# A change to a kernel

A Trainium2 kernel in raw Bass. Each change is traced through the code before it is run; then its result is given, and at the end why.

## The inputs

The reference program's inputs, by name, type and shape:

~~~text
x: float32 [32, 512, 512]
ctx_1024: float32 [32, 512, 512]
itok_SxS2_0_2016: int32 [512, 512]
L0_xattn_igate_w: float32 [8, 1536]
L0_xattn_igate_b: float32 [8]
L0_xattn_fgate_w: float32 [8, 1536]
L0_xattn_fgate_b: float32 [8]
L0_xattn_rpe: float32 [2017, 512]
L0_xattn_ln_w: float32 [512]
L0_xattn_ln_b: float32 [512]
L0_ffn_base_w: float32 [512, 512]
L0_ffn_base_b: float32 [512]
L0_ffn_gate_w: float32 [10, 512]
L0_ffn_lora_A: float32 [8, 16, 512]
L0_ffn_lora_B: float32 [8, 512, 16]
~~~

## The kernel

This version passes the check below. Parts that the changes do not touch are left out, as marked.

~~~python
from contextlib import ExitStack
import concourse.bass as bass
from concourse import mybir
P = 128
F32 = mybir.dt.float32
I32 = mybir.dt.int32
U32 = mybir.dt.uint32
ALU = mybir.AluOpType
ACT = mybir.ActivationFunctionType
AX_X = mybir.AxisListType.X
BANK = 512
LN_EPS = 1e-5
NORM_EPS = 1e-6
ROUTE_SCALING = 2.0
class Stage:
    BEFORE = 3
    def __init__(self, sem, steps):
        self.sem, self.steps = sem, list(steps)
# ... lines 19 to 29 left out
    def at(self, rnd, name, back=0):
        return self.sem, self.done(rnd, name, back)
    def inc(self, name):
        return self.sem, self.step(name)
class Line:
    def __init__(self, sem, steps):
        self.sem, self.steps = sem, list(steps)
        self.number = {s: n + 1 for n, s in enumerate(self.steps)}
        self.taken = 0
    def inc(self, name):
        assert self.steps[self.taken] == name, (name, self.steps[self.taken])
        self.taken += 1
        return self.sem, 1
    def at(self, name):
        return self.sem, self.number[name]
class TwoRounds:
# ... lines 46 to 52 left out
    def at(self, rnd, name, back=0):
        return self.part(name).at(rnd, name, back)
    def inc(self, name):
        return self.part(name).inc(name)
class Round:
    def __init__(self, k, c):
        self.b, self.par, self.half = k * 2 + c, c % 2, k + c // 2
def build(nc, x, ctxt, hops, igate_w, igate_b, fgate_w, fgate_b, rpe, ln_w, ln_b,
          base_w, base_b, gate_w, lora_A, lora_B, out):
    B, S, DIM = x.shape
    NH = igate_w.shape[0]
    DH = DIM // NH
    KT = DIM // P
    ST = S // P
    E_ALL = gate_w.shape[0]
    E, RANK = lora_A.shape[0], lora_A.shape[1]
    ER = E * RANK
    HPT = P // DH
    assert HPT == 2 and ER == P and B * HPT * 2 == P and ST == 4 and KT == 4
    VG = P // B
    SEG_GROUPS = P // VG
    GROUPS = S // VG
    QUARTERS = 4
    X_BUFS = 3
    DIAG = P // QUARTERS
    BODIES = SEG_GROUPS // QUARTERS
    FG = 32
    GR = FG + NH
# ... lines 81 to 86 left out
    DECAYS = 4
# ... lines 88 to 91 left out
    with ExitStack() as ctx:
        def sem(name):
            return ctx.enter_context(nc.semaphore(name))
        psum = ctx.enter_context(nc.psum_tensor("psum", [P, 8 * BANK], F32))
        ARENA = 51900
        arena = ctx.enter_context(nc.sbuf_tensor("arena", [P, ARENA], F32))
        top = [0]
        def place(n):
            top[0] += n
            assert top[0] <= ARENA, top[0]
            return arena[:, top[0] - n:top[0]]
        def bank(n, width=BANK):
            return psum[:, n * BANK:n * BANK + width]
        ident = place(P)
        base_wT = place(KT * DIM).rearrange("p (k o) -> p k o", k=KT)
        route_wT = place(KT * (ER + E_ALL)).rearrange("p (k o) -> p k o", k=KT)
        lora_bT = place(DIM)
        gate_qT = place(KT * GR).rearrange("p (k g) -> p k g", k=KT)
        gate_cT = place(KT * GR).rearrange("p (k g) -> p k g", k=KT)
        ln_w1 = place(DIM)
        ln_b_all = place(DIM)
        base_b_all = place(DIM)
        one = place(1)
        eps_col = place(1)
        experts = place(E_ALL)
        g_b = place(1)
        after_constants = top[0]
        hopsT = place(ST * S).rearrange("p (t v) -> p t v", t=ST)
        x_group = [place(DIM) for _ in range(X_BUFS)]
        x_norm = place(DIM)
        x_stats = place(8)
# ... lines 123 to 128 stand in the diff
        after_hops_small = top[0]
        hop_out = [place(2 * VG * (S - DIAG * (QUARTERS - 1 - c))) for c in range(QUARTERS)]
        top[0] = after_hops_small
        hops_raw = place(ST * S)
        base_raw = place(KT * DIM).rearrange("p (t d) -> p t d", t=KT)
        lora_a_raw = place(DIM)
        gate_raw = place(DIM)
        lora_b_raw = place(KT * ER).rearrange("p (t e r) -> p t e r", t=KT, e=E)
        mgate_raw = place(3 * DIM)
        mgate_sum = place(DIM)
        top[0] = after_constants
        xq = [place(DIM) for _ in range(ST)]
        xq_norm = [place(DIM) for _ in range(2)]
        xq_stats = [place(16) for _ in range(2)]
        context = place(ST * DIM).rearrange("p (t d) -> p t d", t=ST)
        value_mean = [place(NH) for _ in range(2)]
        values = [place(ST * DIM).rearrange("p (t h c) -> p t h c", t=ST, h=NH) for _ in range(2)]
        qT = [place(KT * S).rearrange("p (k s) -> p k s", k=KT) for _ in range(2)]
        kT = [place(KT * S).rearrange("p (k s) -> p k s", k=KT) for _ in range(2)]
        top_pair = [place(HPT * S) for _ in range(2)]
# ... lines 149 to 162 left out
        ffn_xT = [place(DIM).rearrange("p (k s) -> p k s", k=KT) for _ in range(2)]
# ... lines 164 to 166 left out
        g_z, g_m, g_l, g_c, g_zi, g_rows, g_ctx = [place(S) for _ in range(7)]
        statT = [place(ST * GR).rearrange("p (t g) -> p t g", t=ST) for _ in range(2)]
        f_stats = place(16)
        route = place(64)
        hop_dram = [[nc.dram_tensor(f"hop_products_{s}_{c}", (NH * B, DIAG, P * s + DIAG * (c + 1)), F32).ap()
                     for c in range(QUARTERS)] for s in range(ST)]
        top_dram = nc.dram_tensor("gate_rows", (B, NH, S), F32).ap()
        hops_loaded = sem("hops_loaded")
        weights_loaded = sem("weights_loaded")
        gate_rows_zero = sem("gate_rows_zero")
        mgates_loaded = sem("mgates_loaded")
        pool_setup = sem("pool_setup")
        dve_setup = sem("dve_setup")
        pe_setup = sem("pe_setup")
        setup_evac = sem("setup_evac")
        x_group_loaded = [sem(f"x_group_loaded{i}") for i in range(X_BUFS)]
        hop_stored = [sem(f"hop_stored{c}") for c in range(QUARTERS)]
        dve_q = Stage(sem("dve_q"), ["stats", "mean", "norm"])
        pe_q = Stage(sem("pe_q"), ["turn"])
        act_q = Stage(sem("act_q"), ["ln", "rstd", "copy"])
# ... lines 187 to 207 stand in the diff
                order.append(("prod", n, v))
                if v + 2 < VG:
                    order += turn_steps(n, v + 2)
            return order
        def hop_width(n):
            s, c, k = GROUP[n]
            return P * s + DIAG * (c + 1)
        def rows_of(n):
            s, c, k = GROUP[n]
            return SEG_GROUPS * s + c * BODIES + k
        def tiles_before(n):
            return next((m for m in range(n - 1, -1, -1) if GROUP[m][0]), None)
        hop_line = [o for n in range(GROUPS) for o in hop_order(n)]
        turned_tiles = [o for o in hop_line if o[0] != "prod"]
        turned_number = {o: i for i, o in enumerate(turned_tiles)}
        def evacuated_by(step, part):
            return step[0] == "prod" or turned_number[step] % 2 == part
        def turn_bank(step):
            return bank(TURN_BANKS[turned_number[step] % len(TURN_BANKS)])
# ... lines 227 to 229 left out
        pe_h = Line(sem("pe_h"), hop_line)
# ... lines 231 to 263 left out
        act_o = Stage(sem("act_o"), [(n, p) for p in pairs for n in ("turned", "copy", "square")])
        pe_o = Stage(sem("pe_o"), [("back", p) for p in pairs])
        dve_o = Stage(sem("dve_o"), [(n, p) for p in pairs for n in ("sum", "sq_sum")] +
                      ["pos", "den", "eps", "square", "var", "last", "sum_sq", "var_all"])
# ... lines 268 to 313 left out
        x_groups = x.rearrange("b (g v) d -> g v b d", v=VG)
# ... lines 315 to 318 left out
        hop_store = [[d.rearrange("(i p) (k v) m -> i k p (v m)", p=P, v=VG) for d in ds] for ds in hop_dram]
# ... lines 320 to 323 left out
        for t in range(ST):
            jobs.append(([hops_f[:, u, t * P:(t + 1) * P] for u in range(ST)], P, P,
                         hopsT[:, t, :].bitcast(I32), 1.0, False))
        for k in range(KT):
            jobs.append(([base_raw[:, t, k * P:(k + 1) * P] for t in range(KT)], P, P, base_wT[:, k, :], 1.0, False))
        jobs.append(([lora_a_raw[:, k * P:(k + 1) * P] for k in range(KT)], P, ER, route_wT[:, :, 0:ER], 1.0, True))
        jobs.append(([gate_raw[0:E_ALL, k * P:(k + 1) * P] for k in range(KT)], E_ALL, E_ALL,
                     route_wT[:, :, ER:ER + E_ALL], 1.0, True))
        jobs.append(([lora_b_raw[:, t, :, :].rearrange("p e r -> p (e r)") for t in range(KT)], P, P,
                     lora_bT, ROUTE_SCALING, False))
        jobs.append(([mgate_raw[0:GR, k * P:(k + 1) * P] for k in range(KT)], GR, GR, gate_qT, 1.0, True))
        K_SCALE = float(DH) ** -0.5
        jobs.append(([mgate_sum[0:GR, k * P:(k + 1) * P] for k in range(KT)], GR, GR, gate_cT, 1.0 / K_SCALE, True))
        N_WEIGHTS = 16 * 9
        block = ctx.enter_context(nc.Block())
        def hops_over(engine):
            for line in (pe_h, dve_h, act_h):
                engine.wait_ge(*line.at(line.steps[-1]))
            for c in range(QUARTERS):
                engine.wait_ge(hop_stored[c], 32 * (GROUPS // QUARTERS + 1))
            engine.wait_ge(dve_q.sem, dve_q.done(GROUPS - 1, "norm"))
            engine.wait_ge(pe_q.sem, pe_q.done(GROUPS - 1, "turn"))
            engine.wait_ge(act_q.sem, act_q.done(GROUPS - 1, "copy"))
        def rounds(run):
            def body(k, c, which):
                run(Round(k, c + 2) if "n" in which else None, Round(k, c + 1) if "p" in which else None,
                    Round(k, c) if "a" in which else None, Round(k, c - 1) if "f" in which else None,
                    Round(k, c - 2) if "g" in which else None)
            return body
        def batch_loop(engine, run):
            body = rounds(run)
            body(0, -1, "np")
            body(0, 0, "npa")
            body(0, 1, "npaf")
            for c in range(2, B - 2):
                body(0, c, "npafg")
            body(0, B - 2, "pafg")
            body(0, B - 1, "afg")
            body(0, B, "fg")
            body(0, B + 1, "g")
        def hop_copy(engine, copy, line, o, part):
            n = o[1]
            s, c, k = GROUP[n]
            engine.wait_ge(*pe_h.at(o))
            if o[0] == "diag":
# ... lines 369 to 374 stand in the diff
            else:
                v = o[2]
                if v == 0:
                    engine.wait_ge(hop_stored[c], 32 * (n // QUARTERS + 1))
                i = 1 - part
                width = hop_width(n)
                lo = (i * VG + v) * width
                copy(hop_out[c][:, lo:lo + width], bank(3 + 2 * (v % 2) + i, width)).then_inc(*line.inc(o))
        @block.sync
        def _(sp):
            for c in range(QUARTERS):
                sp.sem_inc(hop_stored[c], 32)
            for i in range(2):
                sp.sem_inc(out_stored[i], 32)
            sp.dma_start(hops_raw.bitcast(I32).rearrange("p (t m) -> p t m", t=ST),
                         hops.rearrange("(t p) m -> p t m", p=P)).then_inc(hops_loaded, 16)
            sp.dma_start(base_raw, base_o).then_inc(weights_loaded, 16)
            sp.dma_start(lora_a_raw, lora_A.rearrange("e r d -> (e r) d")).then_inc(weights_loaded, 16)
            sp.dma_start(gate_raw[0:E_ALL, :], gate_w[:, :]).then_inc(weights_loaded, 16)
            for t in range(KT):
                sp.dma_start(lora_b_raw[:, t, :, :],
                             lora_B.rearrange("e (t o) r -> t o e r", t=KT)[t]).then_inc(weights_loaded, 16)
            sp.dma_start(ln_w1, ln_w.partition_broadcast(P)).then_inc(weights_loaded, 16)
            sp.dma_start(ln_b_all, ln_b.partition_broadcast(P)).then_inc(weights_loaded, 16)
            sp.wait_ge(gate_rows_zero, 2)
            for dst, src in ((mgate_raw[0:NH, :], igate_w[:, :]), (mgate_raw[FG:GR, :], fgate_w[:, :]),
                             (g_b[0:NH, :], igate_b.rearrange("(h o) -> h o", o=1)),
# ... lines 402 to 413 stand in the diff
                width = VG * hop_width(n)
                for m in (0, 1) if n == 0 else (n + 1,):
                    if m + X_BUFS < GROUPS:
                        sp.wait_ge(dve_q.sem, dve_q.done(m, "norm"))
                        load_group(m + X_BUFS)
                sp.wait_ge(*dve_h.at(("prod", n, VG - 1)))
                sp.dma_start(hop_store[s][c][1, k, :, :], hop_out[c][:, width:2 * width]).then_inc(hop_stored[c], 16)
            hops_over(sp)
            def load_context(r):
                sp.wait_ge(pe_p.sem, pe_p.done(r.b, ("c", ST - 1), 1))
                sp.wait_ge(pool_p.sem, pool_p.done(r.b, ("center", ST - 1), 1))
                sp.dma_start(context, ctx_tiles[r.b, :, :, :]).then_inc(ctx_loaded, 16)
            def load_queries(r):
                sp.wait_ge(dve_p.sem, dve_p.done(r.b, ("norm", ST - 1), 1))
                for t in tiles:
                    sp.dma_start(xq[t], x_tiles[r.b, t, :, :]).then_inc(xq_loaded[t], 16)
            def load_hop(r, p, query_tiles):
                sp.wait_ge(pe_a.sem, pe_a.done(r.b, ("score", (3 * p - 4) % UNITS), 1 if p < 2 else 0))
                for i in query_tiles:
                    for c in quarters:
                        sp.dma_start(hop_in[p % 2][c * DIAG:(c + 1) * DIAG, :,
                                                   Q_OFF[i]:Q_OFF[i] + P * i + DIAG * (c + 1)],
                                     hop_load[i][c][p, r.b, :, :, :]).then_inc(hop_loaded[p % 2], 16)
            def load_top(r, p):
                sp.wait_ge(act_a.sem, act_a.done(r.b, ("exp", (3 * p - 4) % UNITS), 1 if p < 2 else 0))
                if p == 0:
                    sp.wait_ge(top_stored, r.b * 16 + 16)
                two = slice(HPT * S * p, HPT * S * (p + 1))
                sp.dma_start(top_pair[p % 2], top_rows[r.b, two].partition_broadcast(P)).then_inc(top_loaded[p % 2], 16)
            def load_residual(r, t):
                sp.wait_ge(*dve_f.at(r.b, ("x1", (t - 2) % ST), 1 if t < 2 else 0))
                sp.dma_start(x_res[t % 2], x_tiles[r.b, t, :, :]).then_inc(xr_loaded[t % 2], 16)
            def store_out(r, t):
                tile = r.b * ST + t
                sp.wait_ge(*dve_f.at(r.b, ("out", t)))
                sp.dma_start(out_tiles[tile, :, :], out_tile[t % 2]).then_inc(out_stored[t % 2], 16)
            def run(rn, rp, ra, rf, rg):
                if rp and not ra:
                    load_context(rp)
                    load_queries(rp)
                    sp.wait_ge(dve_setup, 10)
                    sp.wait_ge(pool_setup, 4)
# ... lines 456 to 480 left out
                if rp:
# ... lines 482 to 484 left out
                    sp.wait_ge(dve_p.sem, dve_p.done(rp.b, "cmax"))
                    sp.dma_start(top_dram[rp.b, :, :], g_z[0:NH, :]).then_inc(top_stored, 16)
                    load_top(rp, 0)
                if rf:
                    store_out(rf, 1)
                if ra:
                    load_residual(ra, 0)
                if rp:
                    load_top(rp, 1)
                if rf:
                    store_out(rf, 2)
            batch_loop(sp, run)
            for i in range(2):
                sp.wait_ge(out_stored[i], 16 * (2 * B) + 32)
        @block.gpsimd
        def _(pool):
            for st in (pool_p, pool_a, pool_f):
                st.start(pool)
            nc.gpsimd.memset(ident, 0.0).then_inc(pool_setup, 1)
            pool.wait_ge(pool_setup, 1)
            nc.gpsimd.affine_select(out=ident, in_=ident, compare_op=ALU.not_equal, fill=1.0, base=0,
                                    pattern=[[-1, P]], channel_multiplier=1).then_inc(pool_setup, 1)
# ... lines 507 to 512 stand in the diff
                s, c, k = GROUP[n]
# ... lines 514 to 526 stand in the diff
                        pool.wait_ge(*pe_h.at(turn_steps(tiles_before(n), v)[-1]))
                    for t in range(s):
                        nc.gpsimd.indirect_dma_start(
                            out=rows[v][:, t, :], out_offset=None, in_=rpe[:, :],
                            in_offset=bass.IndirectOffsetOnAxis(ap=here[:, t, v:v + 1].bitcast(U32), axis=0),
                        ).then_inc(gathered[v], 16)
            hops_over(pool)
            nc.gpsimd.memset(hop_in[1], 0.0).then_inc(pool_setup, 1)
            def run(rn, rp, ra, rf, rg):
                def mask_future(r, u):
                    pool.wait_ge(act_a.sem, act_a.done(r.b, ("exp", u)))
                    d = decay[u % DECAYS]
                    if u % 3 == 1:
                        for at in (0, 3 * P):
                            last = nc.gpsimd.affine_select(out=d[:, :, at:at + P], in_=d[:, :, at:at + P],
                                                           compare_op=ALU.is_ge, fill=0.0, base=0,
                                                           pattern=[[0, HPT], [1, P]], channel_multiplier=-1)
                    else:
                        last = nc.gpsimd.affine_select(out=d[:, :, 0:P], in_=d[:, :, 0:P], compare_op=ALU.is_ge,
                                                       fill=0.0, base=0, pattern=[[0, HPT], [1, P]],
                                                       channel_multiplier=-1)
                    last.then_inc(pool_a.sem, pool_a.step(("mask", u)))
                def with_bias(r, t):
                    pool.wait_ge(*dve_f.at(r.b, ("x1", t)))
                    pool.wait_ge(*dve_f.at(r.b, ("out", (t - 2) % ST), 1 if t < 2 else 0))
                    nc.gpsimd.tensor_tensor(x1_b[t % 2], x1[t % 2], base_b_all, ALU.add).then_inc(
                        *pool_f.inc(("x1_b", t)))
                def scale(r, t):
                    pool.wait_ge(xr_loaded[t % 2], r.b * 32 + 16 * (t // 2 + 1))
                    nc.gpsimd.tensor_tensor(x_res[t % 2], x_res[t % 2], ln_b_all, ALU.add).then_inc(
                        *pool_f.inc(("x_b", t)))
                    pool.wait_ge(act_n.sem, act_n.done(r.b, "head_rs"))
                    pool.wait_ge(dve_o.sem, dve_o.done(r.b, "last"))
                    pool.wait_ge(*dve_f.at(r.b, ("x1", (t - 1) % ST), 1 if t < 1 else 0))
                    nc.gpsimd.tensor_tensor(att_w, att[r.par][:, t, :, :],
                                            head_rs[:, t, :].unsqueeze(2).to_broadcast([P, NH, DH]),
                                            ALU.mult).then_inc(*pool_f.inc(("scale", t)))
                    pool.wait_ge(*pool_f.at(r.b, ("scale", t)))
                    flat = att_w.rearrange("p h d -> p (h d)")
                    nc.gpsimd.tensor_tensor(flat, flat, ln_w1, ALU.mult).then_inc(*pool_f.inc(("weight", t)))
# ... lines 567 to 611 left out
            batch_loop(pool, run)
        @block.scalar
        def _(act):
            def rstd(stage, rnd, ln, power, dst, variance, scale=1.0):
                nc.scalar.activation(dst, variance, ACT.Ln, bias=eps_col, scale=scale).then_inc(*stage.inc(ln))
                act.wait_ge(*stage.at(rnd, ln))
                nc.scalar.activation(dst, dst, ACT.Exp, scale=-0.5).then_inc(*stage.inc(power))
            nc.scalar.preload_act_table_set("natural_log_exp_and_others")
            act_q.start(act)
            for st in (act_p, act_a, act_o, act_n, act_f):
                st.start(act)
            act.wait_ge(setup_evac, len(jobs))
            def queries(par, g):
                stats(g)
                turned(par, g)
            def stats(g):
                act.wait_ge(dve_q.sem, dve_q.done(g, "mean"))
                rstd(act_q, g, "ln", "rstd", x_stats[:, 7:8], x_stats[:, 7:8])
            def turned(par, g):
                act.wait_ge(pe_q.sem, pe_q.done(g, "turn"))
# ... lines 632 to 637 stand in the diff
                    stats(n + 1)
                for o in hop_order(n):
                    if o == ("prod", n, VG - 2) and more:
                        if n:
                            act.wait_ge(*pe_h.at(("prod", n - 1, VG - 1)))
                        turned((n + 1) % 2, n + 1)
                    if evacuated_by(o, 1):
                        hop_copy(act, nc.scalar.copy, act_h, o, 1)
                s, c, k = GROUP[n]
                act.wait_ge(*act_h.at(("prod", n, VG - 1)))
                act.dma_start(hop_store[s][c][0, k, :, :], hop_out[c][:, 0:VG * hop_width(n)]).then_inc(hop_stored[c], 16)
            hops_over(act)
            def run(rn, rp, ra, rf, rg):
                def keys(t):
                    act.wait_ge(pe_p.sem, pe_p.done(rp.b, ("c", t)))
                    if t == 0:
                        act.wait_ge(pe_a.sem, pe_a.done(rp.b, ("score", UNITS - 1), 2))
                    nc.scalar.mul(kT[rp.par][:, :, t * P:(t + 1) * P],
                                  bank(C_BANK[t]).rearrange("p (k s) -> p k s", k=KT), K_SCALE).then_inc(
                        act_p.sem, act_p.step(("c", t)))
                def queries(t):
# ... lines 659 to 661 left out
                    nc.scalar.copy(qT[rp.par][:, :, t * P:(t + 1) * P],
                                   bank(X_BANK[t]).rearrange("p (k s) -> p k s", k=KT)).then_inc(
# ... lines 664 to 668 left out
                def unit_decay(r, u):
# ... lines 670 to 675 left out
                    for e in range(HPT):
                        h = HPT * p + e
                        for j, at, width in RUNS[k]:
                            last = nc.scalar.activation(decay[u % DECAYS][:, e, at:at + width],
                                                        top_pair[p % 2][:, e * S + j * P:e * S + j * P + width],
                                                        ACT.Exp, bias=statT[r.par][:, j, h:h + 1], scale=-1.0)
                    last.then_inc(act_a.sem, act_a.step(("exp", u)))
                def pair_turned(r, p):
                    act.wait_ge(pe_a.sem, pe_a.done(r.b, ("value", 3 * p + 2)))
                    act.wait_ge(pe_o.sem, pe_o.done(r.b, ("back", (p - 1) % 4), 1 if p < 1 else 0))
                    nc.scalar.copy(attT, bank(pair_bank(p))).then_inc(act_o.sem, act_o.step(("turned", p)))
                def pair_out(r, p):
                    got = bank(pair_bank(p)).rearrange("p (t e c) -> p t e c", t=ST, e=HPT)
                    act.wait_ge(pe_o.sem, pe_o.done(r.b, ("back", p)))
                    if p == 0:
                        act.wait_ge(*pool_f.at(r.b, ("scale", ST - 1), 2))
                        act.wait_ge(dve_o.sem, dve_o.done(r.b, "last", 2))
                    nc.scalar.copy(att[r.par][:, :, HPT * p:HPT * (p + 1), :], got).then_inc(
                        act_o.sem, act_o.step(("copy", p)))
# ... lines 695 to 703 left out
                def ffn_norm(r, t):
                    act.wait_ge(*dve_f.at(r.b, ("mean", t)))
                    nc.scalar.mul(f_stats[:, 8:9], f_stats[:, 6:7], -1.0).then_inc(*act_f.inc(("minus", t)))
                    rstd(act_f, r.b, ("ln", t), ("rstd", t), f_stats[:, 7:8], f_stats[:, 7:8])
                    act.wait_ge(*act_f.at(r.b, ("rstd", t)))
                    nc.scalar.mul(f_stats[:, 8:9], f_stats[:, 8:9], f_stats[:, 7:8]).then_inc(
                        *act_f.inc(("shift", t)))
                    act.wait_ge(*act_f.at(r.b, ("shift", t)))
                    act.wait_ge(*pe_f.at(r.b, ("turn", (t - 1) % ST), 1 if t < 1 else 0))
                    nc.scalar.activation(ffn_x, x1[t % 2], ACT.Identity, bias=f_stats[:, 8:9],
                                         scale=f_stats[:, 7:8]).then_inc(*act_f.inc(("norm", t)))
                def second_weight(r, t):
                    act.wait_ge(*dve_f.at(r.b, ("top", t)))
                    nc.scalar.activation(route[:, 2:3], route[:, 8:9], ACT.Exp, bias=route[:, 9:10],
                                         scale=-1.0).then_inc(*act_f.inc(("exp", t)))
                def mix_turned(r, t):
                    act.wait_ge(*pe_f.at(r.b, ("mix", t)))
                    act.wait_ge(*pe_f.at(r.b, ("base", (t - 1) % ST), 1 if t < 1 else 0))
                    nc.scalar.copy(mixT, bank(7)[:, MIX_AT:MIX_AT + P]).then_inc(*act_f.inc(("mixT", t)))
                def ffn_turned(r, t):
                    act.wait_ge(*pe_f.at(r.b, ("turn", t)))
                    act.wait_ge(*pe_f.at(r.b, ("base", (t - 2) % ST), 1 if t < 2 else 0))
                    nc.scalar.copy(ffn_xT[t % 2].rearrange("p k s -> p (k s)"), bank(7)).then_inc(
                        *act_f.inc(("xT", t)))
                def gate_context():
                    act.wait_ge(pe_p.sem, pe_p.done(rp.b, "gates"))
                    act.wait_ge(dve_p.sem, dve_p.done(rp.b, "a", 1))
                    nc.scalar.copy(g_ctx[0:GR, :], bank(6)[2 * FG:2 * FG + GR, :]).then_inc(
# ... lines 732 to 744 left out
                def gate_columns():
# ... lines 746 to 748 left out
                    nc.scalar.copy(statT[rp.par],
# ... lines 750 to 852 left out
        def _(dve):
# ... lines 854 to 861 left out
            nc.vector.tensor_copy(hops_f, hops_raw.bitcast(I32).rearrange("p (t m) -> p t m", t=ST)).then_inc(
# ... lines 863 to 872 left out
            def diag_list(s):
                for j in quarters:
                    own = hopsT.bitcast(I32)[j * DIAG:(j + 1) * DIAG, s, s * P:(s + 1) * P].rearrange(
                        "m (c k v) -> m c k v", c=QUARTERS, v=VG)
                    for v in range(VG):
                        nc.vector.tensor_copy(diag_lists[v * DIAG:(v + 1) * DIAG, s, j:QUARTERS, :, j],
                                              own[:, j:QUARTERS, :, v]).then_inc(lists_ready, 1)
            evacuate(range(ST))
            for s in TWO_TILES[0]:
                diag_list(s)
            dve.wait_ge(weights_loaded, N_WEIGHTS)
            dve.wait_ge(mgates_loaded, 16 * 5)
            dve.wait_ge(pool_setup, 3)
            nc.vector.tensor_tensor(mgate_sum[0:GR, :], mgate_raw[0:GR, DIM:2 * DIM], mgate_raw[0:GR, 2 * DIM:3 * DIM],
                                    ALU.add).then_inc(dve_setup, 1)
            nc.vector.tensor_scalar(ln_w1, ln_w1, 1.0, None, ALU.add).then_inc(dve_setup, 1)
            nc.vector.tensor_copy(experts, experts.bitcast(I32)).then_inc(dve_setup, 1)
            evacuate(range(ST, len(jobs)))
            for s in TWO_TILES[1]:
                diag_list(s)
            def query_stats(g):
                dve.wait_ge(x_group_loaded[g % X_BUFS], g // X_BUFS * 64 + 64)
                nc.vector.bn_stats(x_stats[:, 0:6], x_group[g % X_BUFS]).then_inc(dve_q.sem, dve_q.step("stats"))
                dve.wait_ge(dve_q.sem, dve_q.done(g, "stats"))
                nc.vector.bn_aggr(x_stats[:, 6:8], x_stats[:, 0:6]).then_inc(dve_q.sem, dve_q.step("mean"))
            def query_norm(g):
                dve.wait_ge(act_q.sem, act_q.done(g, "rstd"))
                dve.wait_ge(pe_q.sem, pe_q.done(g, "turn", 1))
                nc.vector.tensor_scalar(x_norm, x_group[g % X_BUFS], x_stats[:, 6:7], x_stats[:, 7:8], ALU.subtract,
# ... lines 902 to 907 stand in the diff
                    query_stats(n + 1)
                for o in hop_order(n):
                    if o == ("prod", n, 0) and more:
                        query_norm(n + 1)
                    if evacuated_by(o, 0):
                        hop_copy(dve, nc.vector.tensor_copy, dve_h, o, 0)
            hops_over(dve)
            nc.vector.memset(g_rows, 0.0).then_inc(dve_setup, 1)
            for i in range(2):
                nc.vector.memset(values[i][:, :, :, VC], 1.0).then_inc(dve_setup, 1)
            nc.vector.memset(hop_in[0], 0.0).then_inc(dve_setup, 1)
            dve.wait_ge(dve_setup, 10)
            def run(rn, rp, ra, rf, rg):
                def stats_query(r, t):
                    st = xq_stats[t % 2]
                    dve.wait_ge(xq_loaded[t], r.b * 16 + 16)
                    nc.vector.bn_stats(st[:, 0:6], xq[t]).then_inc(dve_p.sem, dve_p.step(("stats", t)))
                    dve.wait_ge(dve_p.sem, dve_p.done(r.b, ("stats", t)))
                    nc.vector.bn_aggr(st[:, 6:8], st[:, 0:6]).then_inc(dve_p.sem, dve_p.step(("mean", t)))
                def norm_query(r, t):
# ... lines 928 to 980 left out
                def pair_sums(r, p):
                    two = slice(HPT * p, HPT * (p + 1))
                    got = bank(pair_bank(p)).rearrange("p (t e c) -> p t e c", t=ST, e=HPT)
                    dve.wait_ge(act_o.sem, act_o.done(r.b, ("square", p)))
                    nc.vector.tensor_reduce(head_sum[:, :, two], got[:, :, :, 0:VC], AX_X, ALU.add).then_inc(
                        dve_o.sem, dve_o.step(("sum", p)))
                    nc.vector.tensor_reduce(head_sq[:, :, two], att_sq, AX_X, ALU.add).then_inc(
                        dve_o.sem, dve_o.step(("sq_sum", p)))
                def head_variance(r):
# ... lines 990 to 1007 left out
                    nc.vector.tensor_scalar(total, head_sum, -1.0, None, ALU.mult).then_inc(
                        dve_o.sem, dve_o.step("last"))
                    then("last")
# ... lines 1011 to 1015 left out
                def output(r, t):
# ... lines 1017 to 1019 left out
                    nc.vector.tensor_tensor(out_tile[t % 2], bank(6), x1_b[t % 2], ALU.add).then_inc(
                        *dve_f.inc(("out", t)))
                def router(r, t):
# ... lines 1023 to 1026 left out
                    top8, where8, which = route[:, 8:16], route[:, 16:24].bitcast(U32), route[:, 24:26]
# ... lines 1028 to 1031 left out
                    nc.vector.max(top8, scores).then_inc(*dve_f.inc(("top", t)))
                    then("top")
                    nc.vector.max_index(where8, top8, scores).then_inc(*dve_f.inc(("where", t)))
                    then("where")
                    nc.vector.tensor_reduce(which, where8[:, 0:2].unsqueeze(2), AX_X, ALU.max).then_inc(
                        *dve_f.inc(("which", t)))
                    then("which")
                    dve.wait_ge(*act_f.at(r.b, ("exp", t)))
                    nc.vector.tensor_scalar(second, experts[:, 0:E], which[:, 1:2], gap, ALU.is_equal,
                                            ALU.mult).then_inc(*dve_f.inc(("second", t)))
                    then("second")
                    nc.vector.scalar_tensor_tensor(weight, experts[:, 0:E], which[:, 0:1], second, ALU.is_equal,
                                                   ALU.add).then_inc(*dve_f.inc(("both", t)))
                    then("both")
                    nc.vector.tensor_reduce(den, weight, AX_X, ALU.add).then_inc(*dve_f.inc(("pick", t)))
                    then("pick")
                    nc.vector.scalar_tensor_tensor(dz, den, 0.0, den, ALU.is_le, ALU.add).then_inc(*dve_f.inc(("guard", t)))
                    then("guard")
                    nc.vector.reciprocal(rd, dz).then_inc(*dve_f.inc(("rpick", t)))
                    then("rpick")
                    dve.wait_ge(*pe_f.at(r.b, ("mix", (t - 1) % ST), 1 if t < 1 else 0))
                    nc.vector.scalar_tensor_tensor(mix.rearrange("p (e r) -> p e r", e=E),
                                                   Z[:, 0:ER].rearrange("p (e r) -> p e r", e=E), rd,
                                                   weight.unsqueeze(2).to_broadcast([P, E, RANK]), ALU.mult,
                                                   ALU.mult).then_inc(*dve_f.inc(("mix", t)))
                def layer(r, t):
# ... lines 1058 to 1060 left out
                    nc.vector.tensor_tensor(x1[i], att_w.rearrange("p h d -> p (h d)"), x_res[i],
                                            ALU.add).then_inc(*dve_f.inc(("x1", t)))
                    dve.wait_ge(*dve_f.at(r.b, ("x1", t)))
                    nc.vector.bn_stats(f_stats[:, 0:6], x1[i]).then_inc(*dve_f.inc(("stats", t)))
                    dve.wait_ge(*dve_f.at(r.b, ("stats", t)))
                    dve.wait_ge(*act_f.at(r.b, ("norm", (t - 1) % ST), 1 if t < 1 else 0))
                    nc.vector.bn_aggr(f_stats[:, 6:8], f_stats[:, 0:6]).then_inc(*dve_f.inc(("mean", t)))
# ... lines 1068 to 1147 left out
        def _(pe):
# ... lines 1149 to 1153 left out
            for n, (srcs, rows_in, cols, dst, scale, split) in enumerate(jobs):
# ... lines 1155 to 1157 left out
                    pe.wait_ge(setup_evac, n - 7)
                for i, src in enumerate(srcs):
                    last = nc.tensor.transpose(bank(n % 8)[:, i * cols:(i + 1) * cols], src,
                                               ident[0:rows_in, 0:rows_in])
                last.then_inc(pe_setup, 1)
            pe.wait_ge(setup_evac, len(jobs))
            def queries(g):
                pe.wait_ge(dve_q.sem, dve_q.done(g, "norm"))
                pe.wait_ge(act_q.sem, act_q.done(g, "copy", 1))
                for k in range(KT):
                    last = nc.tensor.transpose(bank(QUERY_BANK)[:, k * P:(k + 1) * P], x_norm[:, k * P:(k + 1) * P], ident)
                last.then_inc(pe_q.sem, pe_q.step("turn"))
            queries(0)
            def copied(steps):
                for part, line in ((0, dve_h), (1, act_h)):
                    own = [o for o in steps if evacuated_by(o, part)]
                    if own:
                        pe.wait_ge(*max((line.at(o) for o in own), key=lambda at: at[1]))
            for n in range(GROUPS):
                s, c, k = GROUP[n]
# ... lines 1178 to 1188 stand in the diff
                        own = rows[o[2]][:, o[3], :]
                    if o[0] != "prod":
                        copied(bank_before(o))
                        for q in range(KT):
                            last = nc.tensor.transpose(turn_bank(o)[:, q * P:(q + 1) * P],
                                                       own[:, q * P:(q + 1) * P], ident)
                    else:
                        v = o[2]
                        if v == 1 and n + 1 < GROUPS:
                            queries(n + 1)
# ... lines 1199 to 1205 stand in the diff
                                half = slice(e * DH, (e + 1) * DH)
                                last = nc.tensor.matmul(
                                    psum[p * B:(p + 1) * B, at:at + width],
                                    qt[half, p, v, :], rowsT[c % 2][half, v, p, 0:width], start=True, stop=True)
                    last.then_inc(*pe_h.inc(o))
            hops_over(pe)
            pe.wait_ge(dve_setup, 10)
            def run(rn, rp, ra, rf, rg):
                def turn(b, src):
                    for k in range(KT):
                        last = nc.tensor.transpose(bank(b)[:, k * P:(k + 1) * P], src[:, k * P:(k + 1) * P], ident)
                    return last
                def turn_context(t):
                    if t == 0:
                        pe.wait_ge(ctx_loaded, rp.b * 16 + 16)
                        if rf:
                            pe.wait_ge(dve_o.sem, dve_o.done(rf.b, ("sum", 2)))
                    elif t == 1:
                        if rg:
                            pe.wait_ge(*act_f.at(rg.b, ("mixT", ST - 1)))
                    elif t == 2:
# ... lines 1227 to 1236 left out
                def gates():
                    pe.wait_ge(act_p.sem, act_p.done(rp.b, ("x", ST - 1)))
                    for k in range(KT):
                        for lo, w, src in ((0, gate_qT, qT[rp.par]), (2 * FG, gate_cT, kT[rp.par])):
                            last = nc.tensor.matmul(bank(6)[lo:lo + GR, :], w[:, k, :], src[:, k, :],
                                                    start=(k == 0), stop=(k == KT - 1))
                    last.then_inc(pe_p.sem, pe_p.step("gates"))
                def gate_stats():
# ... lines 1245 to 1248 left out
                    for k in range(KT):
                        last = nc.tensor.transpose(bank(6)[:, k * P:k * P + GR], g_rows[0:GR, k * P:(k + 1) * P],
                                                   ident[0:GR, 0:GR])
                    last.then_inc(pe_p.sem, pe_p.step("stats"))
                def scores(u):
# ... lines 1254 to 1258 left out
                    for n, (j, col, width) in enumerate(RUNS[k]):
                        for e in range(HPT):
                            half = slice(e * DH, (e + 1) * DH)
                            nc.tensor.matmul(psum[:, at[e] + col:at[e] + col + width],
                                             kT[ra.par][half, p, j * P:(j + 1) * P],
                                             qT[ra.par][half, p, j * P:j * P + width],
                                             start=(n == 0), stop=False, skip_group_check=True)
                def hop_scores(u):
                    p, k = u // 3, u % 3
                    at = [((u % 2) * 2 + e) * BANK for e in range(HPT)]
                    if k == 0:
                        pe.wait_ge(hop_loaded[p % 2], (ra.b * 2 + p // 2 + 1) * (16 * ST * QUARTERS))
                    for n, (j, i) in enumerate(BLOCKS[k]):
                        for e in range(HPT):
                            last = nc.tensor.matmul(psum[:, at[e] + n * P:at[e] + (n + 1) * P],
# ... lines 1274 to 1276 left out
                    last.then_inc(pe_a.sem, pe_a.step(("score", u)))
                def weigh(u):
# ... lines 1279 to 1283 left out
                    if k == 0:
                        pe.wait_ge(dve_o.sem, dve_o.done(ra.b, ("sum", (p - 2) % 4), 1 if p < 2 else 0))
                    pe.wait_ge(dve_a.sem, dve_a.done(ra.b, ("mul", u)))
                    for n, (j, at, width) in enumerate(RUNS[k]):
                        for e in range(HPT):
                            last = nc.tensor.matmul(psum[e * DH:(e + 1) * DH,
# ... lines 1290 to 1293 left out
                    last.then_inc(pe_a.sem, pe_a.step(("value", u)))
# ... lines 1295 to 1297 left out
                def turn_mix(r, t):
                    pe.wait_ge(*dve_f.at(r.b, ("mix", t)))
                    nc.tensor.transpose(bank(7)[:, MIX_AT:MIX_AT + P], mix, ident).then_inc(*pe_f.inc(("mix", t)))
                def turn_ffn(r, t):
# ... lines 1302 to 1309 left out
                    turn(7, ffn_x).then_inc(*pe_f.inc(("turn", t)))
                def routes(r, t):
                    pe.wait_ge(*act_f.at(r.b, ("xT", t)))
                    for k in range(KT):
                        last = nc.tensor.matmul(bank(7)[:, 0:ER + E_ALL], ffn_xT[t % 2][:, k, :],
                                                route_wT[:, k, :], start=(k == 0), stop=(k == KT - 1))
                    last.then_inc(*pe_f.inc(("route", t)))
                def base(r, t):
# ... lines 1318 to 1321 left out
                    elif rp:
                        pe.wait_ge(act_p.sem, act_p.done(rp.b, "gctx"))
                        pe.wait_ge(dve_p.sem, dve_p.done(rp.b, "zi"))
                    elif rg:
                        pe.wait_ge(*dve_f.at(rg.b, ("out", ST - 1)))
                    for k in range(KT):
                        if k == KT // 2:
                            turn_mix(r, t)
                        if k == KT - 1 and t + 1 < ST:
# ... lines 1331 to 1335 left out
                    nc.tensor.matmul(bank(6), mixT, lora_bT, start=False, stop=True).then_inc(*pe_f.inc(("base", t)))
                for d in range(DOUBLES):
# ... lines 1338 to 1344 left out
                    if d == 0:
# ... lines 1346 to 1351 left out
                        elif rp:
# ... lines 1353 to 1398 left out
~~~

## The check

Each version is built for the chip and then run in the instruction-level simulator with its race detector on. The run must end, and the outputs must be finite and agree with the reference within bounds. A version can fail by a data race, a semaphore race, a deadlock, NaN or inf, wrong values, a read of memory that it has not written, or a refusal by the build. The simulator fills memory that was never written with NaN and refuses most reads of bytes that still belong to an earlier tile.

## Change 1, to the kernel above

~~~diff
--- before.py
+++ after.py
@@ -123,6 +123,7 @@
         q_turned = [place(KT * VG * B) for _ in range(2)]
         diag_lists = place(ST * QUARTERS * BODIES * QUARTERS).bitcast(I32).rearrange(
             "p (s c k j) -> p s c k j", s=ST, c=QUARTERS, k=BODIES)
+        pack_lists = place(GROUPS // 2).bitcast(I32)
         rows = [place((ST - 1) * DIM).rearrange("p (t d) -> p t d", t=ST - 1) for _ in range(VG)]
         rows_diag = [place((3 + i) * DIM).rearrange("p (j d) -> p j d", j=3 + i) for i in range(2)]
         rowsT = [place(VG * KT * (S - DIAG * (1 - i))).rearrange("p (v k m) -> p v k m", v=VG, k=KT) for i in range(2)]
@@ -187,21 +188,39 @@
         gathered = [sem(f"gathered{v}") for v in range(VG)]
         gathered_diag = [[sem(f"gathered_diag{i}_{j}") for j in range(3 + i)] for i in range(2)]
         lists_ready = sem("diag_lists_ready")
+        packs_loaded = [sem(f"pack_lists_loaded{i}") for i in range(2)]
+        keys_zero = sem("unwritten_keys_zero")
         TURN_BANKS = [0, 1, 2]
         QUERY_BANK = 7
         quarters = range(QUARTERS)
+        FULL = BODIES - 1
+        def partner(k):
+            return k if k == FULL else FULL - 1 - k
         GROUP = []
         TWO_TILES = ((3, 0), (2, 1))
         for two in TWO_TILES:
             for first in range(2):
                 for k in range(BODIES):
-                    GROUP += [(two[(c + first) % 2], c, k) for c in quarters]
+                    GROUP += [(two[(c + first) % 2], c, partner(k) if c % 2 else k) for c in quarters]
         def turn_steps(n, v):
             return [("turn", n, v, t) for t in range(GROUP[n][0])]
+        def whole_blocks(n):
+            s, c, k = GROUP[n]
+            return c + (k == FULL)
         def diag_steps(n):
-            return [("diag", n, j) for j in range(GROUP[n][1] + 1)]
+            return [("diag", n, j) for j in range(whole_blocks(n))]
+        def own_keys(n):
+            return VG * (GROUP[n][2] + 1)
+        def pack_steps(n):
+            return [("pack", n - n % 2)] if GROUP[n][2] != FULL else []
+        def packed_groups(n):
+            return [(n, 0), (n + 1, VG * own_keys(n))]
+        def gathers_diag(n):
+            return whole_blocks(n) + (n % 2 == 0 and GROUP[n][2] != FULL)
+        def last_of_buffer(n):
+            return (pack_steps(n) if n % 2 == 0 else []) or diag_steps(n)
         def hop_order(n):
-            order = ([] if n else diag_steps(n)) + turn_steps(n, 0) + turn_steps(n, 1)
+            order = ([] if n else diag_steps(n)) + ([] if n % 2 else pack_steps(n)) + turn_steps(n, 0) + turn_steps(n, 1)
             for v in range(VG):
                 if v == VG - 1 and n + 1 < GROUPS:
                     order += diag_steps(n + 1)
@@ -369,6 +388,14 @@
                 at = P * s + DIAG * o[2]
                 copy(rowsT[c % 2][:, :, :, at:at + DIAG],
                      turn_bank(o).rearrange("p (k v m) -> p v k m", k=KT, v=VG)).then_inc(*line.inc(o))
+            elif o[0] == "pack":
+                for m, first in packed_groups(n):
+                    ms, mc, mk = GROUP[m]
+                    at = P * ms + DIAG * mc
+                    last = copy(rowsT[mc % 2][:, :, :, at:at + own_keys(m)],
+                                turn_bank(o).rearrange("p (k w) -> p k w", k=KT)[
+                                    :, :, first:first + VG * own_keys(m)].rearrange("p k (v m) -> p v k m", v=VG))
+                last.then_inc(*line.inc(o))
             elif o[0] == "turn":
                 copy(rowsT[c % 2][:, o[2], :, o[3] * P:(o[3] + 1) * P],
                      turn_bank(o).rearrange("p (k m) -> p k m", k=KT)).then_inc(*line.inc(o))
@@ -402,12 +429,23 @@
                              (g_b[FG:GR, :], fgate_b.rearrange("(h o) -> h o", o=1)),
                              (base_b_all, base_b.partition_broadcast(P))):
                 sp.dma_start(dst, src).then_inc(mgates_loaded, 16)
+            def load_packs(half):
+                for n in range(half * GROUPS // 2, (half + 1) * GROUPS // 2, 2):
+                    if pack_steps(n):
+                        for m, first in packed_groups(n):
+                            s, c, k = GROUP[m]
+                            row, key, w = P * s + DIAG * c + VG * k, P * s + DIAG * c, own_keys(m)
+                            sp.dma_start(pack_lists[first:first + VG * w, n // 2:n // 2 + 1],
+                                         hops[row:row + VG, key:key + w].rearrange("v (m o) -> v m o", o=1)).then_inc(
+                                packs_loaded[half], 16)
             def load_group(n):
                 for v in range(VG):
                     sp.dma_start(x_group[n % X_BUFS][v * B:(v + 1) * B, :], x_groups[rows_of(n), v, :, :]).then_inc(
                         x_group_loaded[n % X_BUFS], 16)
             for n in range(X_BUFS):
                 load_group(n)
+            for half in range(2):
+                load_packs(half)
             sp.wait_ge(setup_evac, len(jobs))
             for n in range(GROUPS):
                 s, c, k = GROUP[n]
@@ -507,6 +545,9 @@
             nc.gpsimd.iota(experts.bitcast(I32), pattern=[[1, E_ALL]], base=0,
                            channel_multiplier=0).then_inc(pool_setup, 1)
             pool.wait_ge(pool_setup, 3)
+            nc.gpsimd.memset(rowsT[0][:, :, :, P * (ST - 1):], 0.0).then_inc(keys_zero, 1)
+            nc.gpsimd.memset(rowsT[1][:, :, :, P * (ST - 1):], 0.0).then_inc(keys_zero, 1)
+            nc.gpsimd.memset(rowsT[1][:, :, :, 0:P], 0.0).then_inc(keys_zero, 1)
             pool.wait_ge(setup_evac, ST)
             groups = hopsT.bitcast(I32).rearrange("p t (g v) -> p g t v", v=VG)
             for n in range(GROUPS):
@@ -514,13 +555,17 @@
                 here = groups[:, rows_of(n), 0:s, :] if s else None
                 here_diag = diag_lists[:, s, c, k, :]
                 if n % (GROUPS // 2) == 0:
-                    pool.wait_ge(lists_ready, (n // (GROUPS // 2) + 1) * 2 * QUARTERS * VG)
+                    half = n // (GROUPS // 2)
+                    pool.wait_ge(lists_ready, (half + 1) * 2 * QUARTERS * VG)
+                    pool.wait_ge(packs_loaded[half], 16 * 2 * sum(
+                        1 for m in range(half * GROUPS // 2, (half + 1) * GROUPS // 2, 2) if pack_steps(m)))
                 if n >= 2:
-                    pool.wait_ge(*pe_h.at(diag_steps(n - 2)[-1]))
-                for j in range(c + 1):
+                    pool.wait_ge(*pe_h.at(last_of_buffer(n - 2)[-1]))
+                for j in range(gathers_diag(n)):
+                    own = here_diag[:, j:j + 1] if j < whole_blocks(n) else pack_lists[:, n // 2:n // 2 + 1]
                     nc.gpsimd.indirect_dma_start(
                         out=rows_diag[c % 2][:, j, :], out_offset=None, in_=rpe[:, :],
-                        in_offset=bass.IndirectOffsetOnAxis(ap=here_diag[:, j:j + 1].bitcast(U32), axis=0),
+                        in_offset=bass.IndirectOffsetOnAxis(ap=own.bitcast(U32), axis=0),
                     ).then_inc(gathered_diag[c % 2][j], 16)
                 for v in range(VG if s else 0):
                     if tiles_before(n) is not None:
@@ -632,6 +677,7 @@
                 nc.scalar.copy(q_turned[par], bank(QUERY_BANK)).then_inc(act_q.sem, act_q.step("copy"))
             act.wait_ge(dve_setup, 2)
             queries(0, 0)
+            act.wait_ge(keys_zero, 3)
             for n in range(GROUPS):
                 more = n + 1 < GROUPS
                 if more:
@@ -902,6 +948,7 @@
                                         ALU.mult).then_inc(dve_q.sem, dve_q.step("norm"))
             query_stats(0)
             query_norm(0)
+            dve.wait_ge(keys_zero, 3)
             for n in range(GROUPS):
                 more = n + 1 < GROUPS
                 if more:
@@ -1178,11 +1225,12 @@
                 width = hop_width(n)
                 qt = q_turned[n % 2].rearrange("p (k v b) -> p k v b", k=KT, v=VG)
                 for o in hop_order(n):
-                    if o[0] == "diag":
+                    if o[0] in ("diag", "pack"):
                         i = o[1] % 2
-                        pe.wait_ge(gathered_diag[i][o[2]],
-                                   16 * sum(1 for m in range(i, o[1] + 1, 2) if GROUP[m][1] >= o[2]))
-                        own = rows_diag[i][:, o[2], :]
+                        j = o[2] if o[0] == "diag" else whole_blocks(o[1])
+                        pe.wait_ge(gathered_diag[i][j],
+                                   16 * sum(1 for m in range(i, o[1] + 1, 2) if gathers_diag(m) > j))
+                        own = rows_diag[i][:, j, :]
                     elif o[0] == "turn":
                         if o[3] == 0:
                             pe.wait_ge(gathered[o[2]], 16 * sum(GROUP[m][0] for m in range(n + 1)))
@@ -1199,7 +1247,7 @@
                         if v == 0:
                             pe.wait_ge(act_q.sem, act_q.done(n, "copy"))
                         of = [("prod", n, v - 2)] if v >= 2 else [("prod", n - 1, v + 2)] if n else []
-                        copied(of + diag_steps(n) + turn_steps(n, v))
+                        copied(of + diag_steps(n) + pack_steps(n) + turn_steps(n, v))
                         for p in range(KT):
                             for e in range(HPT):
                                 at = (3 + 2 * (v % 2) + e) * BANK
~~~

### Trace

1. The hunks, in order.
   - `pack_lists`: 64 int32 columns.
   - Semaphores `packs_loaded` (2) and `keys_zero`. `GROUP` gets `partner(k)` for odd quarters. `whole_blocks`, `pack_steps`, `gathers_diag` and `last_of_buffer` are new, and `hop_order` gains a pack step.
   - `hop_copy`: a "pack" branch, two copies from one turn bank into `rowsT[0]` and `rowsT[1]`.
   - sync: `load_packs`, small DMAs from `hops`.
   - gpsimd: three memsets of `rowsT` slices, new waits, and the gather list taken from `diag_lists` or `pack_lists`.
   - scalar and vector: `wait_ge(keys_zero, 3)`.
   - PE: the pack gather wait, and `copied` extended by `pack_steps(n)`.

2. Constants and order. B=32, VG=4, S=512, GROUPS=128, DIAG=32, BODIES=8, FULL=7.
   - n=0 is (3,0,0) and n=1 is (0,1,6); n=2 is (3,2,0) and n=3 is (0,3,6).
   - `partner` swaps 0..6 and fixes 7, so each (s,c,k) still occurs once, and c = n%4 holds. `hop_stored[c]` with `n // QUARTERS + 1` keeps its count. Loads and stores use `rows_of(n)` and k, so they follow the new order.

3. Do two partial blocks fill one 128-row tile? `own_keys(0)`=4 gives 16 rows; `own_keys(1)`=28 gives 112 rows starting at 16. The sum is 128. In the middle, k=3 pairs with 3: 64+64. The largest query in body k is 4k+3 inside its quarter, so keys 0..4k+3 are all that causality needs. This closes.

4. Are the pack indices the right ones? `hops[row:row + VG, key:key + w]` runs v then m, onto partitions first+v*w+m. `diag_lists` takes `hopsT[key, t, query]`, which is `hops[query, key]`, the same quantity as int32.
   - Evacuation takes columns first..first+4w of each k, splits them "(v m)" and writes "p v k m" at P*s+32*c, so the order agrees.
   - The destination has shape [4w,1] and the source [4,w,1]. Element counts and order are equal, and the Trainium skill does not say whether the builder compares shapes. The source cannot merge v and m, since its row step is longer than w. This stays a small risk of refusal. The partition dimension of the destination is dim 0, as DMA requires.

5. Load counts. Each half has 32 pairs, four of them with k=7. 28*2*16=896 is both the total the half's DMAs give and the value waited for, so no partial completion meets the wait. The wait at n=0 covers columns 0..31, and at n=64 columns 32..63. Columns of FULL pairs are never written and never read.

6. Does `rows_diag` hold enough slots? Even buffer: c=2 gives 2 whole plus 1 pack =3, or 3 whole when FULL; it has 3. Odd buffer: c=3 gives 3, or 4 when FULL; it has 4. `gathers_diag` serves both the issue loop and the PE count, `gathers_diag(m) > j`, so the multiples of 16 agree.

7. Is `last_of_buffer(n)[-1]` ever empty, or too early?
   - n=0 has c=0, no diagonal and a pack. An even FULL group has c+1≥1 diagonals. An odd group has c≥1. It is never empty.
   - For an even group the pack follows its diagonals on PE, because the diagonals are emitted in `hop_order(n-1)` and the pack at the head of `hop_order(n)`. Waiting for the pack therefore covers every read of the buffer.

8. Could the later wait deadlock? Pool at n waits for pack n-2, which PE reaches at the start of group n-2. That transpose needs the gathers of pool trip n-2, issued before that trip's row gathers. PE's diag(n-1) comes after pack(n-2) and needs pool trip n-1, whose wait is on a step of group n-3 or earlier. Row gathers of trip n-2 wait on turns of group n-3 or earlier. All waits point backwards.

9. Does pack(n) overwrite `rowsT[1]` while group n-1 still reads it? PE emits pack(n) after ("prod", n-1, 3), and the copier does `engine.wait_ge(*pe_h.at(o))`. Per the Trainium skill's PSUM page, MATMULs start and complete in program order, so those reads are over. `rowsT[0]` was last read by n-2. The other writes of group n+1 go to other columns: turns below P*s, and diagonals j<c.

10. Does group n+1 wait for its packed keys? For odd n, `pack_steps(n)` names ("pack", n-1), so `copied` waits on it. The first of the two copies has no increment, but the second is on the same engine; the Trainium skill calls ScalarE and VectorE queues strict FIFO, and its increment covers the first copy as `last.then_inc` does in `unit_decay`.

11. Is a never-written key read? Products span `width` up to the block's end, but the pack fills only 4(k+1) keys of the last block.
   - First=0 of half 0: `rowsT[0]` has s=3. Columns below 384 come from turns, and 384.. from the first memset. `rowsT[1]` has s=0 with widths 64 and 128, inside the memset of 0:P.
   - First=1: `rowsT[0]` with s=0 reads old s=3 turn data. `rowsT[1]` with s=3 has turns below 384 and the memset above.
   - Half 1, s=2 and 1: every column of both buffers has been written.

12. Do the stale or zero keys alter results? They are future keys within a diagonal block, finite dot products. `mask_future` clears the diagonal tiles of `decay` after exp, and `weigh` waits for the `mul`. The line of that multiply is left out, but these future positions held unmasked products before the change too. Finite times zero stays zero.

13. Are the memsets ordered? ACT and DVE both wait `keys_zero` ≥3, the full count, before any hop copy; PE reads only after `copied`. The slices are SBUF, legal for GpSimd, and mutually disjoint. `rowsT` sits below `after_hops_small`, so the raw weights placed after it do not overlap.

14. Bank use. The pack takes a number in `turned_tiles`, so it rotates over banks 0..2 and goes to one of DVE or ACT. `bank_before` is left out; it is called for every non-product step.

15. Space, in floats: constants about 4555+5*(E_ALL) with E_ALL=10; the middle, `hopsT` through `rowsT`, is 31304 including the 64 new ones; `hop_out` 14848. With E_ALL=10 that is about 50750 of 51900 floats. The growth is 256 bytes a partition.

16. Weighing. The riskiest new access is pack(n) writing `rowsT[1]` a group early; `pe_h.at(o)`, behind products n-1, closes it. Unwritten keys are closed by the three memsets and the GROUP order. What remains is the DMA's unequal shapes at build. The forecast is a pass.

Verdict before the run: it passes the check (chance of passing: 82 in 100).

### Result

The version passed the check. It also gave the right result on a Trainium2 chip.

## Why change 1 passed

A near version failed with a data race:

~~~text
RaceCondition: Single-core race (core 0)
WRITE(arena) without proper synchronization with prior op WRITE(arena) which is Pool instruction #9, but this WRITE is only synchronized with Pool instructions through #8.
Prior Instruction I-4530 :  PL Memset wait:S[pool_setup]>=3 out=[dt.float32@arena_set+20925:[[51900, 128], [480, 16], [1, 96]]] mode=Const constant=0  update:S[unwritten_keys_zero]++1
Current Instruction I-20847 : DVE TensorCopy wait:S[pe_h]>=1 out=[dt.float32@arena_set+20925:[[51900, 128], [480, 16], [1, 4]]] in=[dt.float32@psum_set:[[4096, 128], [4, 4], [128, 4], [1, 4]]] 
~~~

From that version to this one:

~~~diff
--- before.py
+++ after.py
@@ -678,4 +678,5 @@
             act.wait_ge(dve_setup, 2)
             queries(0, 0)
+            act.wait_ge(keys_zero, 3)
             for n in range(GROUPS):
                 more = n + 1 < GROUPS
@@ -948,4 +949,5 @@
             query_stats(0)
             query_norm(0)
+            dve.wait_ge(keys_zero, 3)
             for n in range(GROUPS):
                 more = n + 1 < GROUPS
@@ -1246,6 +1248,4 @@
                             pe.wait_ge(act_q.sem, act_q.done(n, "copy"))
                         of = [("prod", n, v - 2)] if v >= 2 else [("prod", n - 1, v + 2)] if n else []
-                        if n < 2 and v == 0:
-                            pe.wait_ge(keys_zero, 3)
                         copied(of + diag_steps(n) + pack_steps(n) + turn_steps(n, v))
                         for p in range(KT):
~~~

The easiest place to break is the first evacuation into `rowsT`. Pool zeroes the slices that products may read before any copy fills them, while the copiers write the same bytes. The keeper is `wait_ge(keys_zero, 3)` on both ACT and DVE, before any `hop_copy`. Three memsets increment by one each, so 3 means all have landed. PE needs no wait of its own, because it reads behind `copied(...)`, whose steps follow those copies.

The near version had the wait on PE only, just before the first products. That ordered the reads but left the copies' writes unordered. The message names the pair: the Memset of 96 columns at 20925 with row length 480, and the DVE TensorCopy of 4 columns at the same address. Row length 480 is `rowsT[0]`. `S[pe_h]>=1` is the first PE step, the pack of group 0, since `whole_blocks(0)` is 0. Four columns is `own_keys(0)`. DVE's sync reached only Pool instruction #8, and the memset is #9. If the memset landed late it could erase packed keys.

The deciding rule, that two writes of the same bytes by different engines need synchronization, comes from the message and the Trainium skill's account of independent engines. The near version on a chip: not run.

The trace in hindsight. The forecast was right. Step 13 decided it: it has both copiers wait for the full count before any hop copy, and PE read only after `copied`. Step 16 ranked another access as riskiest, but also credits the three memsets.

Step 15 is false: "constants about 4555+5*(E_ALL)" should be 5059+5*E_ALL, so with E_ALL=10 the sum is 51261, not "about 50750". The message's address 20925, less 384 and the 15432 floats before `rowsT`, puts the constants at 5109. The total is then 51261 of 51900, which still fits.

The result settles step 4's doubt over [4w,1] against [4,w,1]. Steps 12 and 14 leaned on left-out lines, the multiply and `bank_before`.

To carry over. When a change adds a memset of a buffer that other engines later fill, check that every engine writing those bytes waits for the memset, itself or through a step that another engine issues after its own wait for it; a wait on the reader alone, placed behind the steps that the writers wait for, does not order the writes.
